# A change to a kernel

A Trainium2 kernel in Tile for eight cores. Each change is traced through the code before it is run; then its result is given, and at the end why.

## The inputs

From the reference program:

~~~python
kernel_name = 'mk_adaln_d1_jaxref_r8_f7d8bc'
~~~

The reference program's inputs, by name, type and shape, before any split over the cores:

~~~text
L0_attn_x: bfloat16 [16, 512, 128]
L0_attn_Win: bfloat16 [128, 256]
L0_attn_bin_: bfloat16 [256]
L0_attn_Bp: bfloat16 [256, 16]
L0_attn_Cp: bfloat16 [16, 256]
L0_attn_Dp: bfloat16 [256]
L0_attn_Wout: bfloat16 [256, 128]
L0_attn_bout: bfloat16 [128]
L0_ffn_Wr: bfloat16 [128, 8]
L0_ffn_br: bfloat16 [8]
L0_ffn_W1: bfloat16 [8, 128, 512]
L0_ffn_b1: bfloat16 [8, 512]
L0_ffn_g1: bfloat16 [8, 512]
L0_ffn_be1: bfloat16 [8, 512]
L0_ffn_W2: bfloat16 [8, 512, 128]
L0_ffn_b2: bfloat16 [8, 128]
L0_ffn_g2: bfloat16 [8, 128]
L0_ffn_be2: bfloat16 [8, 128]
L0_c: bfloat16 [16, 128]
L0_wmod: bfloat16 [128, 768]
~~~

## The kernel

This version passes the check below.

~~~python
from concourse import mybir
import concourse.bass as bass
from concourse.libnrt import PhysicalAddress, get_dma_mask_from_physical
ACT = mybir.ActivationFunctionType
ALU = mybir.AluOpType
AX = mybir.AxisListType
ET = mybir.EngineType
BF = mybir.dt.bfloat16
F32 = mybir.dt.float32
U32 = mybir.dt.uint32
EPS = 1e-5
def input_shard_spec():
    cores = ("core_a", "core_b", "hbm")
    return {"L0_attn_x": (cores, None, None), "L0_c": (cores, None)}
def pump(g, n=1):
    for _ in range(n):
        next(g, None)
def kernel(tc, ins, outs):
    nc = tc.nc
    out = outs[0]
    x = ins["L0_attn_x"]
    with (
        nc.allow_non_contiguous_dma(reason="small parameter vectors"),
        tc.sbuf_pool(name="const", bufs=1) as cp,
        tc.sbuf_pool(name="work", bufs=2) as wp,
        tc.sbuf_pool(name="hp", bufs=3) as hp,
        tc.psum_pool(name="psz", bufs=3) as pz,
        tc.psum_pool(name="pst", bufs=1) as pt,
        tc.psum_pool(name="psq", bufs=2) as pq,
        tc.manual_schedule(engines={ET.PE, ET.DVE, ET.Activation, ET.Pool, ET.SP}),
    ):
        def zt(name="z", dt=F32):
            return pz.tile([128, 512], dt, name=name, tag="z")
        x_sb = cp.tile([128, 2, 4, 128], BF, name="x_sb")
        xv = x.rearrange("b (p t) d -> p b t d", t=4)
        rows1 = cp.tile([6, 128], BF, name="rows1")
        rows2 = cp.tile([96, 128], BF, name="rows2")
        wmod = cp.tile([128, 768], BF, name="wmod")
        win = cp.tile([128, 256], BF, name="win")
        wout = cp.tile([128, 2, 128], BF, name="wout")
        bp = cp.tile([128, 2, 16], BF, name="bp")
        cpt = cp.tile([16, 256], BF, name="cpt")
        bout = cp.tile([1, 128], BF, name="bout")
        wr = cp.tile([128, 8], BF, name="wr")
        br = cp.tile([1, 8], BF, name="br")
        w1 = cp.tile([128, 8, 512], BF, name="w1")
        w2 = cp.tile([128, 8, 4, 128], BF, name="w2")
        ebv = cp.tile([8, 2, 128], BF, name="ebv")
        eb2 = cp.tile([16, 128], BF, name="eb2")
        ident = cp.tile([128, 128], BF, name="ident")
        ones = cp.tile([128, 512], BF, name="ones")
        dec = cp.tile([128, 512], F32, name="dec")
        iota8 = cp.tile([128, 8], F32, name="iota8")
        nhalf = cp.tile([128, 8], F32, name="nhalf")
        w2g = cp.tile([128, 8, 4, 130], BF, name="w2g")
        gbd = cp.tile([128, 4, 8, 16], BF, name="gbd")
        def ldw1(e0, n):
            nc.sync.dma_start(out=w1[:, e0 : e0 + n], in_=ins["L0_ffn_W1"][e0 : e0 + n].rearrange("e d f -> d e f"))
        def ldw2(e0, n):
            nc.sync.dma_start(
                out=w2[:, e0 : e0 + n], in_=ins["L0_ffn_W2"][e0 : e0 + n].rearrange("e (c p) d -> p e c d", c=4)
            )
        nc.gpsimd.memset(ident[:], 1.0)
        nc.gpsimd.affine_select(out=ident[:], in_=ident[:], pattern=[[-1, 128]], compare_op=ALU.is_equal, fill=0.0, base=0, channel_multiplier=1)
        nc.sync.dma_start(out=x_sb[:, 0], in_=xv[:, 0])
        nc.scalar.dma_start(out=rows1[0:2], in_=ins["L0_c"][:, :])
        nc.sync.dma_start(out=rows1[2:4], in_=ins["L0_attn_bin_"].rearrange("(j p) -> j p", p=128))
        nc.scalar.dma_start(out=wmod[:], in_=ins["L0_wmod"][:, :])
        nc.gpsimd.dma_start(out=rows1[4:6], in_=ins["L0_attn_Dp"].rearrange("(j p) -> j p", p=128))
        nc.sync.dma_start(out=win[:], in_=ins["L0_attn_Win"][:, :])
        nc.sync.dma_start(out=x_sb[:, 1], in_=xv[:, 1])
        nc.gpsimd.dma_start(out=cpt[:], in_=ins["L0_attn_Cp"][:, :])
        nc.gpsimd.dma_start(out=bp[:], in_=ins["L0_attn_Bp"].rearrange("(j p) s -> p j s", p=128))
        nc.sync.dma_start(out=wout[:], in_=ins["L0_attn_Wout"].rearrange("(j p) d -> p j d", p=128))
        nc.vector.memset(nhalf[:], -0.5)
        nc.vector.memset(ones[:], 1.0)
        nc.vector.memset(dec[:], 0.9)
        nc.sync.dma_start(out=bout[:], in_=ins["L0_attn_bout"].rearrange("(a d) -> a d", a=1))
        for i, n in enumerate(("L0_ffn_b1", "L0_ffn_g1", "L0_ffn_be1")):
            nc.sync.dma_start(out=rows2[32 * i : 32 * i + 32], in_=ins[n].rearrange("e (c p) -> (e c) p", p=128))
        ldw2(0, 1)
        ldw1(0, 1)
        nc.sync.dma_start(out=wr[:], in_=ins["L0_ffn_Wr"][:, :])
        nc.sync.dma_start(out=br[:], in_=ins["L0_ffn_br"].rearrange("(a d) -> a d", a=1))
        ldw2(1, 1)
        ldw1(1, 1)
        ldw2(2, 2)
        ldw1(2, 2)
        ldw2(4, 2)
        ldw2(6, 2)
        ldw1(4, 2)
        ldw1(6, 2)
        for i, n in enumerate(("L0_ffn_g2", "L0_ffn_be2")):
            nc.sync.dma_start(out=ebv[:, i], in_=ins[n][:, :])
        nc.sync.dma_start(out=eb2[8:16], in_=ins["L0_ffn_b2"][:, :])
        sil = cp.tile([128, 2], F32, name="sil")
        sp = cp.tile([128, 3, 2], BF, name="sp")
        rem = cp.tile([128, 2, 2], F32, name="rem")
        mod = cp.tile([128, 4, 2], F32, name="mod")
        sgn = cp.tile([128, 2, 2, 128], F32, name="sgn")
        gab = cp.tile([128, 2, 2, 128], F32, name="gab")
        gat = cp.tile([128, 2, 2, 128], BF, name="gat")
        wws = cp.tile([128, 2, 2, 128], BF, name="wws")
        pvf = cp.tile([128, 2, 2], F32, name="pvf")
        bc = cp.tile([128, 2, 16], F32, name="bc")
        wsc = cp.tile([128, 2], F32, name="wsc")
        wsk = cp.tile([128, 2, 2, 2, 128], BF, name="wsk")
        gbo = cp.tile([1, 2, 128], BF, name="gbo")
        vecf = cp.tile([128, 3, 8, 4], F32, name="vecf")
        tmp = cp.tile([16, 128], BF, name="tmp")
        tab = cp.tile([8, 2, 512], BF, name="tab")
        mg = pq.tile([128, 2, 512], F32, name="mg", tag="Q")
        def clampgate(i):
            g = mg[:, 1, i * 256 : i * 256 + 256]
            f = lambda a: a[:, i].rearrange("p b d -> p (b d)")
            nc.vector.tensor_scalar(f(sgn), g, 0.0, 0.5, ALU.is_ge, ALU.subtract)
            nc.vector.scalar_tensor_tensor(f(gab), f(sgn), 4.0, g, ALU.mult, ALU.mult)
            nc.vector.scalar_tensor_tensor(f(gat), f(gab), 0.5, f(sgn), ALU.max, ALU.mult)
        def mod_gen():
            ct = pt.tile([128, 512], BF, name="ct", tag="T")
            nc.tensor.transpose(ct[:, 0:6], rows1[:], ident[0:6, 0:6])
            nc.scalar.activation(sil[:], ct[:, 0:2], ACT.Silu)
            nc.scalar.copy(pvf[:].rearrange("p a j -> p (a j)"), ct[:, 2:6])
            yield
            nc.gpsimd.tensor_copy(sp[:, 0], sil[:])
            nc.gpsimd.tensor_tensor(rem[:, 0], sil[:], sp[:, 0], ALU.subtract)
            nc.gpsimd.tensor_copy(sp[:, 1], rem[:, 0])
            nc.gpsimd.tensor_tensor(rem[:, 1], rem[:, 0], sp[:, 1], ALU.subtract)
            nc.gpsimd.tensor_copy(sp[:, 2], rem[:, 1])
            for i, j in enumerate((0, 1, 3, 4)):
                for k in range(3):
                    nc.tensor.matmul(mg[:, 0, 2 * i : 2 * i + 2], wmod[:, j * 128 : j * 128 + 128], sp[:, k], start=k == 0, stop=k == 2)
            gmm(0)
            yield
            m_v = mg[:, 0, 0:8].rearrange("p (i b) -> p i b", b=2)
            nc.vector.tensor_copy(mod[:, 0::2], m_v[:, 0::2])
            nc.vector.tensor_scalar(mod[:, 1::2], m_v[:, 1::2], 1.0, None, ALU.add)
            ct2 = pt.tile([128, 512], BF, name="ct2", tag="T")
            for j in range(2):
                nc.tensor.transpose(ct2[:, j * 16 : j * 16 + 16], cpt[:, j * 128 : j * 128 + 128], ident[0:16, 0:16])
            nc.vector.tensor_tensor(bc[:], bp[:], ct2[:, 0:32].rearrange("p (j s) -> p j s", j=2), ALU.mult)
            nc.vector.tensor_reduce(wsc[:], bc[:], AX.X, ALU.add)
            for i in range(2):
                sc = wsc[:] if i == 0 else pvf[:, 1]
                nc.gpsimd.tensor_tensor(wws[:, i], wout[:], sc.unsqueeze(2).broadcast_to([128, 2, 128]), ALU.mult)
            yield
            clampgate(0)
            nc.gpsimd.tensor_tensor(gbo[:], bout[:].unsqueeze(1).broadcast_to([1, 2, 128]), gat[0:1, 0], ALU.mult)
            yield
            for b in range(2):
                nc.vector.tensor_tensor(wsk[:, b].rearrange("p i j d -> p (i j) d"), wws[:].rearrange("p i j d -> p (i j) d"), gat[:, 0, b].unsqueeze(1).broadcast_to([128, 4, 128]), ALU.mult)
                yield
        def gmm(i):
            j = (2, 5)[i]
            for b in range(2):
                for k in range(3):
                    nc.tensor.matmul(
                        mg[:, 1, (2 * i + b) * 128 : (2 * i + b) * 128 + 128],
                        sp[:, k, b : b + 1].to_broadcast([128, 128]),
                        wmod[:, j * 128 : j * 128 + 128],
                        start=k == 0,
                        stop=k == 2,
                    )
        def prep_vec():
            vp = pt.tile([128, 512], BF, name="vp", tag="T")
            nc.tensor.transpose(vp[:, 0:96], rows2[:], ident[0:96, 0:96])
            nc.scalar.copy(vecf[:].rearrange("p i e c -> p (i e c)"), vp[:, 0:96])
            for i in range(2):
                dg = gbd[:].rearrange("p c e m -> p c (e m)")[:, :, 8 * i : 8 * i + 120 : 17]
                nc.gpsimd.tensor_copy(dg, vecf[:, 1 + i].rearrange("p e c -> p c e"))
        def scale_w2(e, eng):
            if eng == "act":
                for c in range(4):
                    nc.scalar.activation(w2g[:, e, c, 0:128], w2[:, e, c], ACT.Copy, scale=vecf[:, 1, e, c : c + 1])
            else:
                eng.tensor_tensor(w2g[:, e, :, 0:128], w2[:, e], vecf[:, 1, e].unsqueeze(2).broadcast_to([128, 4, 128]), ALU.mult)
        def tables_gen():
            tp = pt.tile([128, 512], F32, name="tp_tab", tag="T")
            for e in range(8):
                for c in range(4):
                    nc.tensor.matmul(tp[0:16, 0:128], gbd[:, c, e], w2[:, e, c], start=e == 0 and c == 0, stop=e == 7 and c == 3)
                if e % 2:
                    yield
            for b in range(2):
                nc.vector.tensor_copy(tab[:, b, 0:128], tp[0:8, 0:128])
            nc.vector.tensor_tensor(tmp[:], tp[0:16, 0:128], eb2[:], ALU.add)
            for b in range(2):
                nc.sync.dma_start(out=tab[:, b, 128:256], in_=tmp[8:16])
                nc.gpsimd.tensor_tensor(tab[:, b, 256:384], ebv[:, 0], gat[0:8, 1, b], ALU.mult)
                nc.gpsimd.tensor_tensor(tab[:, b, 384:512], ebv[:, 1], gat[0:8, 1, b], ALU.mult)
        mine = cp.tile([128, 2, 4, 128], BF, name="mine")
        every = cp.tile([128, 2, 8, 4, 128], BF, name="every")
        def rsqrt(out_ap, var_ap, n):
            ve = wp.tile([128, 8], F32, name="ve")
            nc.vector.tensor_scalar(ve[:, :n], var_ap, EPS, None, ALU.add)
            nc.gpsimd.tensor_tensor(out_ap, ve[:, :n], nhalf[:, :n], ALU.pow)
        def ln_gen(src, xsrc, dst, b, name, i, cpy=None):
            mv = wp.tile([128, 4, 2], F32, name=name + "mv")
            st = wp.tile([128, 4, 6], F32, name=name + "st")
            for t in range(4):
                nc.vector.bn_stats(st[:, t], src[:, t])
            for t in range(4):
                nc.vector.bn_aggr(mv[:, t], st[:, t])
            rs = wp.tile([128, 4], F32, name=name + "rs")
            rsqrt(rs[:], mv[:, :, 1], 4)
            if cpy is not None:
                nc.scalar.copy(cpy[:], src)
            yield
            xn = wp.tile([128, 4, 128], BF, name=name + "xn")
            tp = zt(name=name + "tp", dt=BF)
            for t in range(4):
                nc.vector.tensor_scalar(xn[:, t], xsrc[:, t], mv[:, t, 0:1], rs[:, t : t + 1], ALU.subtract, ALU.mult)
                nc.tensor.transpose(tp[:, t * 128 : t * 128 + 128], xn[:, t], ident[:])
            yield
            nc.scalar.activation(dst[:], tp[:], ACT.Identity, bias=mod[:, 2 * i, b : b + 1], scale=mod[:, 2 * i + 1, b : b + 1])
        def phase1(b, R):
            hT = wp.tile([128, 512], BF, name="hT")
            yield from ln_gen(x_sb[:, b], x_sb[:, b], hT, b, "l1", 0)
            yield
            xi = wp.tile([128, 2, 512], BF, name="xi")
            for j in range(2):
                u = zt(name="u")
                nc.tensor.matmul(u[:], win[:, j * 128 : j * 128 + 128], hT[:], start=True, stop=True)
                nc.scalar.activation(xi[:, j], u[:], ACT.Silu, bias=pvf[:, 0, j : j + 1])
            yield
            xpt = pq.tile([128, 2, 512], F32, name="xp", tag="Q")
            xp = xpt[:, 0]
            nc.tensor.matmul(xp, ident[:], x_sb[:, b].rearrange("p t d -> p (t d)"), start=True, stop=False)
            nc.tensor.matmul(xp.rearrange("p (t d) -> p t d", t=4), ones[0:1, 0:128], gbo[:, b].unsqueeze(1).broadcast_to([1, 4, 128]), start=False, stop=False)
            si = zt(name="si")
            siv = si[:].rearrange("d (p t) -> d p t", t=4)
            for j in range(2):
                nc.tensor.matmul(siv, wsk[:, b, 0, j], xi[:, j].rearrange("i (t p) -> i p t", t=4), start=j == 0, stop=j == 1)
            z1 = wp.tile([128, 512], BF, name="z1")
            nc.vector.tensor_tensor_scan(z1[:], dec[:], si[:], 0.0, ALU.mult, ALU.add)
            for t in range(4):
                for j in range(2):
                    nc.tensor.matmul(xp[:, t * 128 : t * 128 + 128], xi[:, j, t * 128 : t * 128 + 128], wsk[:, b, 1, j], start=False, stop=False)
            yield
            z1v = z1[:].rearrange("d (p t) -> d t p", t=4)
            for t in range(4):
                nc.tensor.matmul(xp[:, t * 128 : t * 128 + 128], z1v[:, t], ident[:], start=False, stop=t == 3)
            x1 = wp.tile([128, 4, 128], F32, name="x1")
            x2T = wp.tile([128, 512], BF, name="x2T")
            xp3 = xp.rearrange("p (t d) -> p t d", t=4)
            yield from ln_gen(xp3, x1, x2T, b, "l2", 1, x1)
            R.update(x1=x1, x2T=x2T)
            yield
            lg = zt(name="lg")
            for t in range(4):
                nc.tensor.matmul(lg[:, t * 8 : t * 8 + 8], x2T[:, t * 128 : t * 128 + 128], wr[:], start=True, stop=False)
                nc.tensor.matmul(lg[:, t * 8 : t * 8 + 8], ones[0:1, 0:128], br[:], start=False, stop=True)
            R["lg"] = lg
        def routing(b, R):
            lg = R["lg"]
            ls = wp.tile([128, 4, 8], F32, name="ls")
            nc.vector.tensor_copy(ls[:].rearrange("p t e -> p (t e)"), lg[:, 0:32])
            mx = wp.tile([128, 4, 8], F32, name="mx")
            mi = wp.tile([128, 4, 8], U32, name="mi")
            for t in range(4):
                nc.vector.max(mx[:, t], ls[:, t])
            for t in range(4):
                nc.vector.max_index(mi[:, t], mx[:, t], ls[:, t])
            ix = wp.tile([128, 4, 2], F32, name="ix")
            nc.vector.tensor_copy(ix[:], mi[:, :, 0:2])
            df = wp.tile([128, 4], F32, name="df")
            nc.vector.tensor_tensor(df[:], mx[:, :, 0], mx[:, :, 1], ALU.subtract)
            ab = wp.tile([128, 2, 4], F32, name="ab")
            nc.vector.tensor_tensor(ab[:, 0], ix[:, :, 0], ix[:, :, 1], ALU.min)
            nc.vector.tensor_tensor(ab[:, 1], ix[:, :, 0], ix[:, :, 1], ALU.max)
            sw = wp.tile([128, 4], F32, name="sw")
            nc.vector.tensor_tensor(sw[:], ix[:, :, 0], ix[:, :, 1], ALU.is_lt)
            oh = wp.tile([128, 2, 4, 8], F32, name="oh")
            nc.vector.tensor_tensor(
                oh[:].rearrange("p k t e -> p (k t) e"),
                ab[:].rearrange("p k t -> p (k t)").unsqueeze(2).broadcast_to([128, 8, 8]),
                iota8[:].unsqueeze(1).broadcast_to([128, 8, 8]),
                ALU.is_equal,
            )
            nc.vector.scalar_tensor_tensor(df[:], sw[:], 0.5, df[:], ALU.subtract, ALU.mult)
            gt = wp.tile([128, 2, 4], F32, name="gt")
            nc.scalar.activation(gt[:, 0], df[:], ACT.Tanh)
            R.update(oh=oh, gt=gt)
        def gates_gen(R):
            oh, gt = R["oh"], R["gt"]
            nc.vector.tensor_scalar(gt[:, 1], gt[:, 0], -0.5, 0.5, ALU.mult, ALU.add)
            nc.vector.tensor_scalar(gt[:, 0], gt[:, 0], 0.5, 0.5, ALU.mult, ALU.add)
            ohb = wp.tile([128, 3, 4, 8], BF, name="ohb")
            nc.vector.tensor_copy(ohb[:, 0:2], oh[:])
            gm2 = wp.tile([128, 2, 4, 8], F32, name="gm2")
            nc.vector.tensor_tensor(
                gm2[:].rearrange("p k t e -> p (k t) e"),
                oh[:].rearrange("p k t e -> p (k t) e"),
                gt[:].rearrange("p k t -> p (k t)").unsqueeze(2).broadcast_to([128, 8, 8]),
                ALU.mult,
            )
            nc.vector.tensor_tensor(ohb[:, 2], gm2[:, 0], gm2[:, 1], ALU.add)
            yield
            ohT = wp.tile([8, 3, 512], BF, name="ohT")
            R["ohT"] = ohT
            for k in range(3):
                o_ps = pt.tile([128, 512], BF, name="o_ps", tag="T")
                for t in range(4):
                    nc.tensor.transpose(o_ps[0:8, t * 128 : t * 128 + 128], ohb[:, k, t], ident[:])
                nc.vector.tensor_copy(ohT[:, k], o_ps[0:8, :])
                yield
        hs_split = (3, 2)
        def mm1(b, e, R, H, c):
            if c == 0:
                H["h"] = hp.tile([128, 4, 512], BF, name="h")
                H["hs"] = hp.tile([128, 4, 512], BF, name="hs")
            h, hs = H["h"], H["hs"]
            z = zt(name="zf")
            nc.tensor.matmul(z[:], w1[:, e, c * 128 : c * 128 + 128], R["x2T"][:], start=True, stop=True)
            nc.scalar.activation(h[:, c], z[:], ACT.Relu, bias=vecf[:, 0, e, c : c + 1])
            n = hs_split[b]
            if c == n - 1:
                nc.vector.tensor_tensor(hs[:, 0:n], h[:, 0:n], h[:, 0:n], ALU.mult)
            if c >= n:
                nc.gpsimd.tensor_tensor(hs[:, c], h[:, c], h[:, c], ALU.mult)
        def mm2(e, H, t):
            if t == 0:
                H["Q"] = pq.tile([128, 2, 512], F32, name="Q", tag="Q")
            Q = H["Q"]
            o = (t % 2) * 130
            for c in range(4):
                nc.tensor.matmul(Q[:, t // 2, o : o + 129], H["h"][:, c, t * 128 : t * 128 + 128], w2g[:, e, c, 0:129], start=c == 0, stop=c == 3)
        def mm2s(H):
            Q = H["Q"]
            for t in range(4):
                o = (t % 2) * 130
                for c in range(4):
                    nc.tensor.matmul(Q[:, t // 2, o + 129 : o + 130], H["hs"][:, c, t * 128 : t * 128 + 128], ones[:, 0:1], start=c == 0, stop=c == 3)
        def select(e, H, R, k):
            if e == 0 and k == 0:
                R["S"] = wp.tile([128, 2, 4, 130], F32, name="S")
            S = R["S"]
            Qv = H["Q"][:, :, 0:260].rearrange("p a (b f) -> p a b f", b=2)
            Sv = S[:, k].rearrange("p (a b) f -> p a b f", a=2)
            if e == k:
                nc.vector.tensor_copy(Sv, Qv)
            elif e - k in range(1, 7):
                ohu = R["oh"][:].bitcast(U32)
                mask = ohu[:, k, :, e].rearrange("p (a b) -> p a b", a=2).unsqueeze(3).broadcast_to([128, 2, 2, 130])
                nc.vector.copy_predicated(Sv, mask, Qv)
        def ln2_gen(b, R):
            S, ohT, gt = R["S"], R["ohT"], R["gt"]
            nm = wp.tile([128, 2, 4], F32, name="nm")
            m2 = wp.tile([128, 2, 4], F32, name="m2")
            va = wp.tile([128, 2, 4], F32, name="va")
            rs = wp.tile([128, 2, 4], F32, name="rs")
            r = wp.tile([128, 2, 4, 128], BF, name="r")
            st2 = wp.tile([128, 2, 2, 4], F32, name="st2")
            for k in range(2):
                nc.vector.tensor_scalar(nm[:, k], S[:, k, :, 128], -1.0 / 512, None, ALU.mult)
                nc.vector.tensor_tensor(m2[:, k], nm[:, k], nm[:, k], ALU.mult)
                nc.vector.scalar_tensor_tensor(va[:, k], S[:, k, :, 129], 1.0 / 512, m2[:, k], ALU.mult, ALU.subtract)
                rsqrt(rs[:, k], va[:, k], 4)
                yield
                for th in range(2):
                    T1 = pt.tile([128, 2, 256], F32, name="T1", tag="T")
                    for tt in range(2):
                        t = th * 2 + tt
                        nc.tensor.matmul(T1[:, tt], ohT[:, k, t * 128 : t * 128 + 128], tab[:, b, 0:256], start=True, stop=True)
                    for tt in range(2):
                        t = th * 2 + tt
                        v = wp.tile([128, 128], F32, name="v")
                        nc.vector.scalar_tensor_tensor(v[:], T1[:, tt, 0:128], nm[:, k, t : t + 1], S[:, k, t, 0:128], ALU.mult, ALU.add)
                        v2 = wp.tile([128, 128], F32, name="v2")
                        nc.vector.scalar_tensor_tensor(v2[:], v[:], rs[:, k, t : t + 1], T1[:, tt, 128:256], ALU.mult, ALU.add)
                        nc.scalar.activation(r[:, k, t], v2[:], ACT.Relu, accum_out=st2[:, 0, k, t : t + 1])
                        scr = wp.tile([128, 128], BF, name="scr")
                        nc.scalar.activation(scr[:], r[:, k, t], ACT.Square, accum_out=st2[:, 1, k, t : t + 1])
                        yield
            mm = wp.tile([128, 8], F32, name="mm")
            mq = wp.tile([128, 8], F32, name="mq")
            vb = wp.tile([128, 8], F32, name="vb")
            rs2 = wp.tile([128, 8], F32, name="rs2")
            al = wp.tile([128, 8], F32, name="al")
            nc.vector.tensor_scalar(mm[:], st2[:, 0].rearrange("p k t -> p (k t)"), 1.0 / 128, None, ALU.mult)
            nc.vector.tensor_tensor(mq[:], mm[:], mm[:], ALU.mult)
            nc.vector.scalar_tensor_tensor(vb[:], st2[:, 1].rearrange("p k t -> p (k t)"), 1.0 / 128, mq[:], ALU.mult, ALU.subtract)
            rsqrt(rs2[:], vb[:], 8)
            yield
            nc.vector.tensor_tensor(al[:], rs2[:], gt[:].rearrange("p k t -> p (k t)"), ALU.mult)
            for t in range(4):
                T2 = pt.tile([128, 512], F32, name="T2", tag="T")
                ts = slice(t * 128, t * 128 + 128)
                nc.tensor.matmul(T2[:, 0:128], ohT[:, 0, ts], tab[:, b, 256:384], start=True, stop=True)
                nc.tensor.matmul(T2[:, 128:256], ohT[:, 1, ts], tab[:, b, 256:384], start=True, stop=True)
                nc.tensor.matmul(T2[:, 256:384], ohT[:, 2, ts], tab[:, b, 384:512], start=True, stop=True)
                acc = wp.tile([128, 128], F32, name="acc")
                nc.vector.tensor_tensor(acc[:], R["x1"][:, t], T2[:, 256:384], ALU.add)
                w = wp.tile([128, 2, 128], F32, name="w")
                for k in range(2):
                    u = k * 4 + t
                    nc.vector.scalar_tensor_tensor(w[:, k], r[:, k, t], mm[:, u : u + 1], T2[:, k * 128 : k * 128 + 128], ALU.subtract, ALU.mult)
                nc.vector.scalar_tensor_tensor(acc[:], w[:, 0], al[:, t : t + 1], acc[:], ALU.mult, ALU.add)
                nc.vector.scalar_tensor_tensor(mine[:, b, t], w[:, 1], al[:, 4 + t : 5 + t], acc[:], ALU.mult, ALU.add)
                yield
        Rs = [{}, {}]
        A, B, M, T = phase1(0, Rs[0]), phase1(1, Rs[1]), mod_gen(), tables_gen()
        pump(A)
        pump(M)
        nc.gpsimd.memset(gbd[:], 0.0)
        pump(M)
        pump(B)
        pump(A)
        pump(M)
        pump(A)
        pump(M)
        pump(A)
        pump(M)
        prep_vec()
        pump(A)
        pump(B)
        pump(B)
        pump(M)
        nc.gpsimd.memset(eb2[0:8], 0.0)
        nc.gpsimd.memset(w2g[:, :, :, 128:130], 1.0)
        nc.gpsimd.iota(iota8[:], pattern=[[1, 8]], base=0, channel_multiplier=0, allow_small_or_imprecise_dtypes=True)
        scale_w2(0, nc.gpsimd)
        pump(B)
        pump(A)
        gmm(1)
        pump(T)
        pump(A)
        scale_w2(1, nc.gpsimd)
        pump(A)
        pump(B)
        steps = [(b, e) for b in range(2) for e in range(8)]
        Hs = [{} for _ in steps]
        for c in range(4):
            mm1(0, 0, Rs[0], Hs[0], c)
        pump(A)
        routing(0, Rs[0])
        pump(B)
        clampgate(1)
        def bg0():
            yield from B
            routing(1, Rs[1])
            yield
            yield from T
            yield from gates_gen(Rs[0])
            yield from gates_gen(Rs[1])
        bg = [bg0(), None]
        for s, (b, e) in enumerate(steps):
            if b == 1 and e == 0:
                pump(bg[0], 100)
            for t in range(4):
                if s + 1 < len(steps):
                    mm1(*steps[s + 1], Rs[steps[s + 1][0]], Hs[s + 1], t)
                mm2(e, Hs[s], t)
                if s > 0 and t in (0, 2):
                    select(steps[s - 1][1], Hs[s - 1], Rs[steps[s - 1][0]], t // 2)
                if b == 0:
                    pump(bg[0], 1)
                elif e >= 1:
                    if bg[1] is None:
                        bg[1] = ln2_gen(0, Rs[0])
                    pump(bg[1], 1)
            mm2s(Hs[s])
            if b == 0 and e + 2 < 8:
                scale_w2(e + 2, nc.gpsimd)
        pump(bg[1], 100)
        for k in range(2):
            select(7, Hs[15], Rs[1], k)
        pump(ln2_gen(1, Rs[1]), 100)
        ov = out.rearrange("(r b) (p t) d -> p b r t d", b=2, t=4)
        nc.vector.tensor_copy(every[:, :, 0], mine[:])
        with tc.collective(replica_groups=[list(range(8))], shared_outs=[every[:]], sems=2) as cc:
            for arm in tc.SwitchCoreId([ET.Pool, ET.SP, ET.Activation], n=128):
                pa = arm.pa
                chip0 = pa.phys - pa.phys % 8
                rank = arm.logical % 8
                peers = {PhysicalAddress.from_phys(p, node_id=arm.node_id_4).to_logical() % 8: p for p in range(chip0, chip0 + 8)}
                dst = peers[0]
                dpa = PhysicalAddress.from_phys(dst, node_id=arm.node_id_4)
                if rank == 0:
                    cc.wait_entry_barrier(synchronizes=[every[:]])
                    inc = sum(bin(get_dma_mask_from_physical(peers[r], dst)).count("1") for r in range(1, 8))
                    for b in range(2):
                        cc.wait_inc(cc.sems[b], inc, acquire=[every[:, b]])
                        (nc.sync if b == 0 else nc.scalar).dma_start(out=ov[:, b], in_=every[:, b])
                else:
                    mask = get_dma_mask_from_physical(pa.phys, dst)
                    for b in range(2):
                        cc.remote_dma(every[:, b, rank], mine[:, b], remote_sem=cc.sems[b], pid=dpa.pnc, routing_id=dpa.rid, dma_engine_mask=mask)
~~~

## The check

Each version is built for the chip and then run in the instruction-level simulator with its race detector on. The run must end, and the outputs must be finite and agree with the reference within bounds. A version can fail by a data race, a semaphore race, a deadlock, NaN or inf, wrong values, a read of memory that it has not written, or a refusal by the build. The simulator fills memory that was never written with NaN and refuses most reads of bytes that still belong to an earlier tile. Tile gives a tile its slot at its first write; tiles of one tag take their slots in the order in which the code first writes them, while other ready work may be reordered; a deadlock over slots is found when the kernel is built.

## Change 1, to the kernel above

~~~diff
--- before.py
+++ after.py
@@ -64,13 +64,13 @@
         nc.gpsimd.affine_select(out=ident[:], in_=ident[:], pattern=[[-1, 128]], compare_op=ALU.is_equal, fill=0.0, base=0, channel_multiplier=1)
         nc.sync.dma_start(out=x_sb[:, 0], in_=xv[:, 0])
         nc.scalar.dma_start(out=rows1[0:2], in_=ins["L0_c"][:, :])
-        nc.sync.dma_start(out=rows1[2:4], in_=ins["L0_attn_bin_"].rearrange("(j p) -> j p", p=128))
+        nc.sync.dma_start(out=x_sb[:, 1], in_=xv[:, 1])
         nc.scalar.dma_start(out=wmod[:], in_=ins["L0_wmod"][:, :])
         nc.gpsimd.dma_start(out=rows1[4:6], in_=ins["L0_attn_Dp"].rearrange("(j p) -> j p", p=128))
+        nc.gpsimd.dma_start(out=rows1[2:4], in_=ins["L0_attn_bin_"].rearrange("(j p) -> j p", p=128))
         nc.sync.dma_start(out=win[:], in_=ins["L0_attn_Win"][:, :])
-        nc.sync.dma_start(out=x_sb[:, 1], in_=xv[:, 1])
         nc.gpsimd.dma_start(out=cpt[:], in_=ins["L0_attn_Cp"][:, :])
-        nc.gpsimd.dma_start(out=bp[:], in_=ins["L0_attn_Bp"].rearrange("(j p) s -> p j s", p=128))
+        nc.sync.dma_start(out=bp[:], in_=ins["L0_attn_Bp"].rearrange("(j p) s -> p j s", p=128))
         nc.sync.dma_start(out=wout[:], in_=ins["L0_attn_Wout"].rearrange("(j p) d -> p j d", p=128))
         nc.vector.memset(nhalf[:], -0.5)
         nc.vector.memset(ones[:], 1.0)
@@ -94,8 +94,7 @@
             nc.sync.dma_start(out=ebv[:, i], in_=ins[n][:, :])
         nc.sync.dma_start(out=eb2[8:16], in_=ins["L0_ffn_b2"][:, :])
         sil = cp.tile([128, 2], F32, name="sil")
-        sp = cp.tile([128, 3, 2], BF, name="sp")
-        rem = cp.tile([128, 2, 2], F32, name="rem")
+        wmf = cp.tile([128, 768], F32, name="wmf")
         mod = cp.tile([128, 4, 2], F32, name="mod")
         sgn = cp.tile([128, 2, 2, 128], F32, name="sgn")
         gab = cp.tile([128, 2, 2, 128], F32, name="gab")
@@ -120,21 +119,16 @@
             ct = pt.tile([128, 512], BF, name="ct", tag="T")
             nc.tensor.transpose(ct[:, 0:6], rows1[:], ident[0:6, 0:6])
             nc.scalar.activation(sil[:], ct[:, 0:2], ACT.Silu)
+            nc.scalar.copy(wmf[:], wmod[:])
             nc.scalar.copy(pvf[:].rearrange("p a j -> p (a j)"), ct[:, 2:6])
             yield
-            nc.gpsimd.tensor_copy(sp[:, 0], sil[:])
-            nc.gpsimd.tensor_tensor(rem[:, 0], sil[:], sp[:, 0], ALU.subtract)
-            nc.gpsimd.tensor_copy(sp[:, 1], rem[:, 0])
-            nc.gpsimd.tensor_tensor(rem[:, 1], rem[:, 0], sp[:, 1], ALU.subtract)
-            nc.gpsimd.tensor_copy(sp[:, 2], rem[:, 1])
             for i, j in enumerate((0, 1, 3, 4)):
-                for k in range(3):
-                    nc.tensor.matmul(mg[:, 0, 2 * i : 2 * i + 2], wmod[:, j * 128 : j * 128 + 128], sp[:, k], start=k == 0, stop=k == 2)
-            gmm(0)
+                nc.tensor.matmul(mg[:, 0, 2 * i : 2 * i + 2], wmf[:, j * 128 : j * 128 + 128], sil[:], start=True, stop=True)
             yield
             m_v = mg[:, 0, 0:8].rearrange("p (i b) -> p i b", b=2)
             nc.vector.tensor_copy(mod[:, 0::2], m_v[:, 0::2])
             nc.vector.tensor_scalar(mod[:, 1::2], m_v[:, 1::2], 1.0, None, ALU.add)
+            yield
             ct2 = pt.tile([128, 512], BF, name="ct2", tag="T")
             for j in range(2):
                 nc.tensor.transpose(ct2[:, j * 16 : j * 16 + 16], cpt[:, j * 128 : j * 128 + 128], ident[0:16, 0:16])
@@ -143,6 +137,7 @@
             for i in range(2):
                 sc = wsc[:] if i == 0 else pvf[:, 1]
                 nc.gpsimd.tensor_tensor(wws[:, i], wout[:], sc.unsqueeze(2).broadcast_to([128, 2, 128]), ALU.mult)
+            gmm(0)
             yield
             clampgate(0)
             nc.gpsimd.tensor_tensor(gbo[:], bout[:].unsqueeze(1).broadcast_to([1, 2, 128]), gat[0:1, 0], ALU.mult)
@@ -153,14 +148,13 @@
         def gmm(i):
             j = (2, 5)[i]
             for b in range(2):
-                for k in range(3):
-                    nc.tensor.matmul(
-                        mg[:, 1, (2 * i + b) * 128 : (2 * i + b) * 128 + 128],
-                        sp[:, k, b : b + 1].to_broadcast([128, 128]),
-                        wmod[:, j * 128 : j * 128 + 128],
-                        start=k == 0,
-                        stop=k == 2,
-                    )
+                nc.tensor.matmul(
+                    mg[:, 1, (2 * i + b) * 128 : (2 * i + b) * 128 + 128],
+                    sil[:, b : b + 1].to_broadcast([128, 128]),
+                    wmf[:, j * 128 : j * 128 + 128],
+                    start=True,
+                    stop=True,
+                )
         def prep_vec():
             vp = pt.tile([128, 512], BF, name="vp", tag="T")
             nc.tensor.transpose(vp[:, 0:96], rows2[:], ident[0:96, 0:96])
@@ -212,7 +206,10 @@
                 nc.vector.tensor_scalar(xn[:, t], xsrc[:, t], mv[:, t, 0:1], rs[:, t : t + 1], ALU.subtract, ALU.mult)
                 nc.tensor.transpose(tp[:, t * 128 : t * 128 + 128], xn[:, t], ident[:])
             yield
-            nc.scalar.activation(dst[:], tp[:], ACT.Identity, bias=mod[:, 2 * i, b : b + 1], scale=mod[:, 2 * i + 1, b : b + 1])
+            if b == 0:
+                nc.vector.tensor_scalar(dst[:], tp[:], mod[:, 2 * i + 1, b : b + 1], mod[:, 2 * i, b : b + 1], ALU.mult, ALU.add)
+            else:
+                nc.scalar.activation(dst[:], tp[:], ACT.Identity, bias=mod[:, 2 * i, b : b + 1], scale=mod[:, 2 * i + 1, b : b + 1])
         def phase1(b, R):
             hT = wp.tile([128, 512], BF, name="hT")
             yield from ln_gen(x_sb[:, b], x_sb[:, b], hT, b, "l1", 0)
@@ -223,16 +220,16 @@
                 nc.tensor.matmul(u[:], win[:, j * 128 : j * 128 + 128], hT[:], start=True, stop=True)
                 nc.scalar.activation(xi[:, j], u[:], ACT.Silu, bias=pvf[:, 0, j : j + 1])
             yield
-            xpt = pq.tile([128, 2, 512], F32, name="xp", tag="Q")
-            xp = xpt[:, 0]
-            nc.tensor.matmul(xp, ident[:], x_sb[:, b].rearrange("p t d -> p (t d)"), start=True, stop=False)
-            nc.tensor.matmul(xp.rearrange("p (t d) -> p t d", t=4), ones[0:1, 0:128], gbo[:, b].unsqueeze(1).broadcast_to([1, 4, 128]), start=False, stop=False)
             si = zt(name="si")
             siv = si[:].rearrange("d (p t) -> d p t", t=4)
             for j in range(2):
                 nc.tensor.matmul(siv, wsk[:, b, 0, j], xi[:, j].rearrange("i (t p) -> i p t", t=4), start=j == 0, stop=j == 1)
             z1 = wp.tile([128, 512], BF, name="z1")
             nc.vector.tensor_tensor_scan(z1[:], dec[:], si[:], 0.0, ALU.mult, ALU.add)
+            xpt = pq.tile([128, 2, 512], F32, name="xp", tag="Q")
+            xp = xpt[:, 0]
+            nc.tensor.matmul(xp, ident[:], x_sb[:, b].rearrange("p t d -> p (t d)"), start=True, stop=False)
+            nc.tensor.matmul(xp.rearrange("p (t d) -> p t d", t=4), ones[0:1, 0:128], gbo[:, b].unsqueeze(1).broadcast_to([1, 4, 128]), start=False, stop=False)
             for t in range(4):
                 for j in range(2):
                     nc.tensor.matmul(xp[:, t * 128 : t * 128 + 128], xi[:, j, t * 128 : t * 128 + 128], wsk[:, b, 1, j], start=False, stop=False)
@@ -304,7 +301,7 @@
                     nc.tensor.transpose(o_ps[0:8, t * 128 : t * 128 + 128], ohb[:, k, t], ident[:])
                 nc.vector.tensor_copy(ohT[:, k], o_ps[0:8, :])
                 yield
-        hs_split = (3, 2)
+        hs_split = (1, 2)
         def mm1(b, e, R, H, c):
             if c == 0:
                 H["h"] = hp.tile([128, 4, 512], BF, name="h")
@@ -314,10 +311,10 @@
             nc.tensor.matmul(z[:], w1[:, e, c * 128 : c * 128 + 128], R["x2T"][:], start=True, stop=True)
             nc.scalar.activation(h[:, c], z[:], ACT.Relu, bias=vecf[:, 0, e, c : c + 1])
             n = hs_split[b]
-            if c == n - 1:
-                nc.vector.tensor_tensor(hs[:, 0:n], h[:, 0:n], h[:, 0:n], ALU.mult)
-            if c >= n:
+            if c < n:
                 nc.gpsimd.tensor_tensor(hs[:, c], h[:, c], h[:, c], ALU.mult)
+            if c == 3:
+                nc.vector.tensor_tensor(hs[:, n:4], h[:, n:4], h[:, n:4], ALU.mult)
         def mm2(e, H, t):
             if t == 0:
                 H["Q"] = pq.tile([128, 2, 512], F32, name="Q", tag="Q")
@@ -325,12 +322,10 @@
             o = (t % 2) * 130
             for c in range(4):
                 nc.tensor.matmul(Q[:, t // 2, o : o + 129], H["h"][:, c, t * 128 : t * 128 + 128], w2g[:, e, c, 0:129], start=c == 0, stop=c == 3)
-        def mm2s(H):
-            Q = H["Q"]
-            for t in range(4):
-                o = (t % 2) * 130
-                for c in range(4):
-                    nc.tensor.matmul(Q[:, t // 2, o + 129 : o + 130], H["hs"][:, c, t * 128 : t * 128 + 128], ones[:, 0:1], start=c == 0, stop=c == 3)
+        def mm2s(H, t):
+            o = (t % 2) * 130
+            for c in range(4):
+                nc.tensor.matmul(H["Q"][:, t // 2, o + 129 : o + 130], H["hs"][:, c, t * 128 : t * 128 + 128], ones[:, 0:1], start=c == 0, stop=c == 3)
         def select(e, H, R, k):
             if e == 0 and k == 0:
                 R["S"] = wp.tile([128, 2, 4, 130], F32, name="S")
@@ -343,7 +338,9 @@
                 ohu = R["oh"][:].bitcast(U32)
                 mask = ohu[:, k, :, e].rearrange("p (a b) -> p a b", a=2).unsqueeze(3).broadcast_to([128, 2, 2, 130])
                 nc.vector.copy_predicated(Sv, mask, Qv)
-        def ln2_gen(b, R):
+        def ttile():
+            return pt.tile([128, 512], F32, name="T", tag="T")
+        def ln2_gen(b, R, ttile):
             S, ohT, gt = R["S"], R["ohT"], R["gt"]
             nm = wp.tile([128, 2, 4], F32, name="nm")
             m2 = wp.tile([128, 2, 4], F32, name="m2")
@@ -358,7 +355,7 @@
                 rsqrt(rs[:, k], va[:, k], 4)
                 yield
                 for th in range(2):
-                    T1 = pt.tile([128, 2, 256], F32, name="T1", tag="T")
+                    T1 = ttile()[:].rearrange("p (a d) -> p a d", a=2)
                     for tt in range(2):
                         t = th * 2 + tt
                         nc.tensor.matmul(T1[:, tt], ohT[:, k, t * 128 : t * 128 + 128], tab[:, b, 0:256], start=True, stop=True)
@@ -384,7 +381,7 @@
             yield
             nc.vector.tensor_tensor(al[:], rs2[:], gt[:].rearrange("p k t -> p (k t)"), ALU.mult)
             for t in range(4):
-                T2 = pt.tile([128, 512], F32, name="T2", tag="T")
+                T2 = ttile()
                 ts = slice(t * 128, t * 128 + 128)
                 nc.tensor.matmul(T2[:, 0:128], ohT[:, 0, ts], tab[:, b, 256:384], start=True, stop=True)
                 nc.tensor.matmul(T2[:, 128:256], ohT[:, 1, ts], tab[:, b, 256:384], start=True, stop=True)
@@ -402,70 +399,70 @@
         A, B, M, T = phase1(0, Rs[0]), phase1(1, Rs[1]), mod_gen(), tables_gen()
         pump(A)
         pump(M)
-        nc.gpsimd.memset(gbd[:], 0.0)
-        pump(M)
         pump(B)
-        pump(A)
-        pump(M)
-        pump(A)
-        pump(M)
-        pump(A)
-        pump(M)
-        prep_vec()
-        pump(A)
+        pump(M)
+        pump(A)
+        pump(M)
+        pump(A)
+        pump(A)
+        pump(M)
+        pump(M)
+        pump(M)
         pump(B)
         pump(B)
-        pump(M)
-        nc.gpsimd.memset(eb2[0:8], 0.0)
+        pump(A)
+        pump(M)
+        nc.gpsimd.memset(gbd[:], 0.0)
+        prep_vec()
+        pump(A)
+        pump(B)
         nc.gpsimd.memset(w2g[:, :, :, 128:130], 1.0)
-        nc.gpsimd.iota(iota8[:], pattern=[[1, 8]], base=0, channel_multiplier=0, allow_small_or_imprecise_dtypes=True)
         scale_w2(0, nc.gpsimd)
         pump(B)
         pump(A)
-        gmm(1)
-        pump(T)
-        pump(A)
-        scale_w2(1, nc.gpsimd)
-        pump(A)
-        pump(B)
+        pump(A)
         steps = [(b, e) for b in range(2) for e in range(8)]
         Hs = [{} for _ in steps]
+        nc.gpsimd.iota(iota8[:], pattern=[[1, 8]], base=0, channel_multiplier=0, allow_small_or_imprecise_dtypes=True)
         for c in range(4):
             mm1(0, 0, Rs[0], Hs[0], c)
         pump(A)
         routing(0, Rs[0])
-        pump(B)
-        clampgate(1)
+        scale_w2(1, nc.gpsimd)
+        nc.gpsimd.memset(eb2[0:8], 0.0)
+        gmm(1)
         def bg0():
             yield from B
+            yield
             routing(1, Rs[1])
+            yield
+            clampgate(1)
             yield
             yield from T
             yield from gates_gen(Rs[0])
             yield from gates_gen(Rs[1])
         bg = [bg0(), None]
         for s, (b, e) in enumerate(steps):
+            if s > 0:
+                for k in range(2):
+                    select(steps[s - 1][1], Hs[s - 1], Rs[steps[s - 1][0]], k)
             if b == 1 and e == 0:
                 pump(bg[0], 100)
+                bg[1] = ln2_gen(0, Rs[0], ttile)
             for t in range(4):
                 if s + 1 < len(steps):
                     mm1(*steps[s + 1], Rs[steps[s + 1][0]], Hs[s + 1], t)
                 mm2(e, Hs[s], t)
-                if s > 0 and t in (0, 2):
-                    select(steps[s - 1][1], Hs[s - 1], Rs[steps[s - 1][0]], t // 2)
-                if b == 0:
-                    pump(bg[0], 1)
-                elif e >= 1:
-                    if bg[1] is None:
-                        bg[1] = ln2_gen(0, Rs[0])
-                    pump(bg[1], 1)
-            mm2s(Hs[s])
+                if t >= 2:
+                    mm2s(Hs[s], 2 * t - 4)
+                    mm2s(Hs[s], 2 * t - 3)
+                pump(bg[b], 1)
             if b == 0 and e + 2 < 8:
                 scale_w2(e + 2, nc.gpsimd)
         pump(bg[1], 100)
         for k in range(2):
             select(7, Hs[15], Rs[1], k)
-        pump(ln2_gen(1, Rs[1]), 100)
+        pump(ln2_gen(1, Rs[1], lambda: zt("T")), 100)
         ov = out.rearrange("(r b) (p t) d -> p b r t d", b=2, t=4)
         nc.vector.tensor_copy(every[:, :, 0], mine[:])
         with tc.collective(replica_groups=[list(range(8))], shared_outs=[every[:]], sems=2) as cc:
~~~

### Trace

1. Hunks in order, without judgement.
 - DMA queues: `x_sb[:, 1]` moves up on SP, `rows1[2:4]` goes to Pool, `bp` goes to SP.
 - `sp`/`rem` go and `wmf` [128,768] F32 arrives. `mod_gen` and `gmm` use single fp32 matmuls, with an added `yield` and `gmm(0)` moved after `wws`.
 - `ln_gen`: for b == 0 the affine moves to DVE.
 - `phase1`: the `xp` block (tag "Q") moves after the scan.
 - `hs_split`, `mm1`, `mm2s`: Pool squares the first n chunks and DVE the rest; `mm2s` takes a t.
 - `ln2_gen` takes a `ttile`: tag "T" for batch 0, tag "z" for batch 1.
 - Pump order rewritten; `gmm(1)` and `clampgate(1)` move later; selects move to the head of each step.

2. DMA moves. Are all six rows of `rows1` written before the transpose? Rows 0:2 come on ACT, rows 2:4 and 4:6 on Pool, all traced before `mod_gen`, so Tile inserts the waits. `bp` keeps its name and bytes. Closed by `rows1[2:4]` still being loaded whole.

3. fp32 modulation. `nc.scalar.copy(wmf[:], wmod[:])` writes all 768 columns at M1, before M2 reads them. `sil` is F32 [128,2], so both operands are fp32, and `sil[:, b : b + 1].to_broadcast([128, 128])` is a stationary with free step 0. The outputs are 2 and 128 columns, inside one bank. Each group is `start=True, stop=True`, and no group stays open in bank 0 or 1 of `mg`. The first-matmul flag clears written-bits, not data (the Trainium skill, PSUM), so `gmm(1)` does not damage the gate columns of `gmm(0)`. Nothing fails here.

4. Segment numbering, for the pump list. M1 ct/sil/wmf/pvf; M2 mg bank 0; M3 mod; M4 wws and `gmm(0)`; M5 `clampgate(0)`, gbo; M6 wsk[0]; M7 wsk[1]. Phase segments: 1 stats; 2 xn and transposes; 3 hT; 4 xi; 5 si, scan, xp; 6 z1 transposes into xp, l2 stats and copy to x1; 7 xn; 8 x2T; 9 lg.

5. Run of the new list: A1, M1, B1, M2, A2, M3, A3, A4, M4, M5, M6, B2, B3, A5, M7, `prep_vec`, A6, B4, `scale_w2(0)`, B5, A7, A8, iota, four `mm1`, A9, `routing(0)`, `scale_w2(1)`, `gmm(1)`.
 - A3 reads `mod` after M3: in order.
 - A5 reads wsk[0] and gbo after M6 and M5; B5 reads wsk[1] after M7: in order.
 - `mm1` reads `R["x2T"]`, set at A8, and `vecf`, set in `prep_vec`: in order.
 - `routing(0)` reads `iota8` after its write.
 Every read has a writer earlier in the code. B has been pumped exactly five times: once after M1, twice before A5, once after A6, once after `scale_w2(0)`. So B6 is not issued before the loop. In the passing code a sixth `pump(B)` and `clampgate(1)` stood before the loop.

6. Tag "z", 3 slots. A2 and A3 are separated only by M3; lg of A is read in `routing(0)` at once; lg of B lives across two pumps with one `zf` at a time. No more than three are alive. Tag "T", 1 slot: ct, ct2, vp, then tp_tab held through T with no other "T" write between, then o_ps. Closed by bg0 running T before `gates_gen`, and by `pump(bg[0], 100)` before `ln2_gen(0)`.

7. Tag "Q", 2 slots, first writes in code order: `mg` (M2), xp_A (A5), xp_B (B5), Q0 (step 0), Q1 and on.
 - `mg` takes one slot. Its last accessor is `clampgate(1)`, which reads `g = mg[:, 1, 256:512]`.
 - xp_A takes the second. Its last readers are the A6 stats and `nc.scalar.copy(cpy[:], src)`; A7 uses `x1`.
 - xp_B at B5 finds both taken, but A6 is earlier in code, so it gets xp_A's slot. This one closes.

8. Is there a slot for Q0? At s=0, t=0 the code runs `mm1(...)`, then `mm2(e, Hs[s], t)`, whose first matmul writes Q0, and only then `pump(bg[b], 1)`.
 - `mg` is still held: `clampgate(1)` sits in `bg0` after `yield from B`, `routing(1, Rs[1])` and their yields, several pumps later.
 - xp_B is still held: its last matmuls `nc.tensor.matmul(xp[:, t * 128 : ...], z1v[:, t], ident[:], start=False, stop=t == 3)` and its readers are in B6, which the first `pump(bg[0], 1)` issues after that `mm2`.
 Both slots are live and Q0 has none.

9. Can B6 pass the blocked `mm2`? The context holds `tc.manual_schedule(engines={ET.PE, ET.DVE, ET.Activation, ET.Pool, ET.SP})`, naming PE. As its name says, PE keeps the written order, so the z1 matmuls into xp_B stand behind Q0's first matmul on PE, and B6's statistics depend on them. Q0 waits for the release of xp_B, and that release waits for PE work behind Q0. The other slot does not help: `clampgate(1)` is on DVE behind the B6 to B9 vector work and `routing(1)`, which need the same blocked PE queue. The cycle closes in both slots. Were ready PE work free to overtake, B6 would drain xp_B and Q0 would start; the printed lines do not show `manual_schedule` allowing that.

10. Remaining places. Pool and DVE squares: n=1 gives chunk 0 on Pool and 1:4 on DVE at c == 3; n=2 gives 0,1 and 2:4, so all four chunks are written before `mm2s`. `mm2s` at t=2 does t 0,1 and at t=3 does 2,3, after the `mm2` of those t. Selects at a step head read Q(s-1), whose sums were issued in the previous step. For b == 0, `nc.vector.tensor_scalar(dst[:], tp[:], ...)` has one PSUM tensor input and two F32 pointer scalars: legal. `zt("T")` is F32 with tag "z", one bank. None adds a fault.

11. Weighing. Values, operand rules and initialisation hold. The one fault is the two-slot tag "Q" at the first `mm2`: with PE and DVE in written order it is certain on every schedule and is found when the kernel is built. The forecast is a deadlock over slots; the only doubt is whether the scheduler may lift the B6 matmuls over the blocked one.

Verdict before the run: it deadlocks (chance of passing: 9 in 100).

### Result

The version deadlocked.

~~~text
concourse.bass_interp.DeadlockException: Deadlock detected!
Tile Q_414 (needed by I-415, InstMatmult from kernel.py::324) is waiting for a slot of tag 'Q' (without tag= or offset=, a tile's tag is its name) of pool 'psq' (bufs=2); all of that tag's slots are held by mg_185, xp_330.
If the tiles on a line above must be live at the same time, raise bufs= for their tag or give some of them another tag.
Core 0, ins I-416, InstMatmult from kernel.py::324 deadlocked waiting for instruction I-415, InstMatmult from kernel.py::324 to start in instruction I-416
Core 0, ins I-417, InstMatmult from kernel.py::324 deadlocked waiting for instruction I-416, InstMatmult from kernel.py::324 to start in instruction I-417
Core 0, ins I-419, InstMatmult from kernel.py::239 deadlocked waiting for instruction I-418, InstMatmult from kernel.py::324 to start in instruction I-419
Core 0, ins I-420, InstMatmult from kernel.py::239 deadlocked waiting for instruction I-419, InstMatmult from kernel.py::239 to start in instruction I-420
Core 0, ins I-421, InstMatmult from kernel.py::239 deadlocked waiting for instruction I-420, InstMatmult from kernel.py::239 to start in instruction I-421
Core 0, ins I-422, InstMatmult from kernel.py::239 deadlocked waiting for instruction I-419, InstMatmult from kernels/tile_own_5
~~~

## Trying a fix

Steps 8 and 9 found this: `Q_414`, first written by I-415, needs a `psq` slot while `mg_185` and `xp_330` hold both. The repair must put the last uses of `xp_330` ahead of I-415; the sixth `pump(B)`, dropped by the change, supplies that while `clampgate(1)` stays late.

~~~diff
--- before.py
+++ after.py
@@ -429,4 +429,5 @@
         pump(A)
         routing(0, Rs[0])
+        pump(B)
         scale_w2(1, nc.gpsimd)
         nc.gpsimd.memset(eb2[0:8], 0.0)
~~~

B6 now drains xp_B before Q0's first matmul, so Q0 takes that slot. `mg` stays held through step 0, since the four pumps bring B7, B8, B9 and `routing(1)`. Q1 still has a slot, because the select at the head of step 1 is Q0's last reader. `clampgate(1)` follows in the fifth pump and needs no blocked matmul. Tag "z" stays within three. The remaining risk is a numeric or build fault that the deadlock hid. Chance of passing: 87 in 100.

The patched version passed the check.

The run confirms that draining `xp_330` before the loop is enough to end the deadlock; the patched version was not run on a chip. The patch cures the fault by putting B6 back ahead of the loop and leaves the rest of the change in place. The try says that the repair must drain `xp_330`, and that is too strict. Calling `clampgate(1)` right after `gmm(1)`, before the loop, would instead free the slot of `mg` for Q0; that variant was not run.

## Why change 1 failed

The deciding rule is that a tile takes its slot at its first write and, when all slots of its tag are held, waits until one of them is released. The wait becomes a cycle when every such release needs work that stands behind that write on an engine kept in written order. Here the z1 matmuls of B6, which `xp_330` still needs, stand behind the first matmul of `Q_414` on PE, and `clampgate(1)`, the last reader of `mg_185`, stands on DVE behind the statistics of B6. The check's description gives the first half, and the message shows the matmuls waiting for one another in order.

In the kernel before change 1 a sixth `pump(B)` and `clampgate(1)` stood before the loop, so both slots could be freed without Q0's first write.

On a chip. The build stops while the instructions are being ordered, so no program exists and nothing reaches a chip.

The trace in hindsight. The forecast was right, by the true cause. Steps 7, 8 and 9 decided it. In the failing version `clampgate(1)` comes in the sixth background pump. In the patched version it comes in the fifth, still after the first write of Q1, and that version passes: one slot freed before the loop is enough, because the select at the head of step 1 frees the slot of Q0.

Step 9 left open whether PE work might overtake, resting on the name of `manual_schedule`. The message settles it: I-419 waits for I-418 to start.

To carry over. When a reader or a draining segment is moved from before a loop into its background generator, list the tiles of each tag still alive at the loop's first allocation and compare with `bufs`. If they fill all the slots, check that at least one of them can be released without any work that stands, directly or through a dependency, behind the waiting instruction on an engine kept in written order. Repeat the count at the next allocations.
